# A change to a kernel

A Trainium2 kernel in Tile. Each change is traced through the code before it is run; then its result is given, and at the end why.

## The kernel

This version passes the check below. Parts that the changes do not touch are left out, as marked.

~~~python
from contextlib import ExitStack
from itertools import groupby
import concourse.bass as bass
import concourse.tile as tile
from concourse import mybir
from concourse._compat import with_exitstack
F32 = mybir.dt.float32
BF16 = mybir.dt.bfloat16
U8 = mybir.dt.uint8
U32 = mybir.dt.uint32
I32 = mybir.dt.int32
AF = mybir.ActivationFunctionType
ALU = mybir.AluOpType
AX = mybir.AxisListType
P = 128
B = 8
S = 128
D = 256
NC = D // P
T = B * S
# ... lines 21 to 27 left out
C_ID, C_LE, C_GT, C_CAUS, C_BO16, C_ONES = 0, 128, 256, 384, 512, 640
C_HM16, C_HM8, C_IOTA, C_COST, C_FREQ, C_NST = 768, 776, 792, 800, 808, 812
# ... lines 30 to 34 left out
def mm(nc, out, pairs):
    for i, (lhsT, rhs) in enumerate(pairs):
        nc.tensor.matmul(out, lhsT, rhs, start=(i == 0), stop=(i == len(pairs) - 1))
class Ctx:
    def __init__(self, nc, tc, a):
        self.nc, self.tc, self.a = nc, tc, a
        self.turn = 0
    def evac(self, out, in_):
        self.turn += 1
        if self.turn % 2:
            self.nc.scalar.copy(out, in_)
        else:
            self.nc.vector.tensor_copy(out, in_)
    def psum(self, shape, dtype, tag, bufs):
        if self.scores:
            tag, bufs = (tag, self.scores[tag]) if tag in self.scores else ("tr", self.scores["tr"])
        return self.ps.tile(list(shape), dtype, tag=tag, name=f"ps_{tag}", bufs=bufs)
    def mmt(self, shape=(P, 512), dtype=F32):
        return self.psum(shape, dtype, "mm", 4)
    def trt(self, shape=(P, 4, P), dtype=F32):
        return self.psum(shape, dtype, "tr", 2)
    def ot(self, shape=(P, D)):
        return self.psum(shape, F32, "o", 2)
    def pot(self):
        return self.psum((P, 4, P), F32, "po", 1)
    def banks(self, scores=None):
        self.bank.close()
        self.turn += 1
        self.scores = scores
        self.ps = self.bank.enter_context(
            self.tc.tile_pool(name=f"ps{self.turn}", bufs=2, space=bass.MemoryType.PSUM, reuse_waits="tile")
# ... lines 66 to 68 left out
    def weights(self, pack, rows=None):
        nc = self.nc
        w = self.wp.tile([P, W_COLS], F32, tag="w", name="w", bufs=2)
        if pack.shape[0] == P:
            nc.sync.dma_start(w[:, 0 : pack.shape[1]], pack)
        else:
            nc.sync.dma_start(w[:, 0 : pack.shape[0]], pack.partition_broadcast(P))
        if rows is not None:
            m = rows.shape[0]
            r = self.wp.tile([P, R_COLS], F32, tag="r", name="r", bufs=2)
            nc.sync.dma_start(r[:, 0:m], rows.partition_broadcast(P))
            return w, r
        return w
    def exp_table(self, keep=True):
        ins = self.nc.scalar.preload_act_table_set("natural_log_exp_and_others")
        if keep:
            self.tc.keep_in_program_order(ins)
    def rsqrt(self, out, x):
        nc = self.nc
        t = self.sm.tile(list(x.shape), F32, name="rs_t", bufs=4)
        nc.scalar.activation(t, x, AF.Ln)
        nc.scalar.activation(out, t, AF.Exp, scale=-0.5)
        nc.vector.tensor_tensor(t, out, out, ALU.mult)
        nc.vector.scalar_tensor_tensor(t, t, -0.5, x, ALU.mult, ALU.mult)
        nc.vector.scalar_tensor_tensor(out, t, 1.5, out, ALU.add, ALU.mult)
    def stream(self, pack):
        w = self.wp.tile([P, ST_COLS], F32, tag="st", name="st", bufs=2)
        self.nc.sync.dma_start(w[:, 0 : pack.shape[1]], pack)
        return w
    def norm(self, bias=None):
        nc, x = self.nc, self.x
        stats = self.sm.tile([P, B, 6], F32, name="ln_stats")
        mv = self.sm.tile([P, B, 2], F32, name="ln_mv")
        rstd = self.sm.tile([P, B], F32, name="ln_rstd")
        for b in range(B):
            nc.vector.bn_stats(stats[:, b, :], x[:, b, :])
            nc.vector.bn_aggr(mv[:, b, :], stats[:, b, :])
        var = self.sm.tile([P, B], F32, name="ln_var")
        nc.vector.tensor_scalar(var, mv[:, :, 1], 1e-05, None, ALU.add)
        self.exp_table()
        self.rsqrt(rstd, var)
        xn = self.xp.tile([P, B, D], F32, name="xn", bufs=1)
        xnT = self.xp.tile([P, NC, T], F32, name="xnT", bufs=1)
        for b in range(B):
            nc.vector.tensor_scalar(
                xn[:, b, :], x[:, b, :], mv[:, b, 0:1], rstd[:, b : b + 1], ALU.subtract, ALU.mult
            )
            if bias is not None:
                nc.gpsimd.tensor_tensor(x[:, b, :], x[:, b, :], bias, ALU.add)
        for g in range(2):
            for c in range(NC):
                pt = self.trt()
                for j in range(4):
                    nc.tensor.transpose(pt[:, j, :], xn[:, 4 * g + j, c * P : (c + 1) * P], self.ident)
                self.evac(xnT[:, c, g * 512 : (g + 1) * 512], pt.rearrange("p j t -> p (j t)"))
        return xn, xnT
    def add_x(self, b, y):
        self.nc.vector.tensor_tensor(self.x[:, b, :], y, self.x[:, b, :], ALU.add)
def tok(b):
    return slice(b * S, (b + 1) * S)
def scores(k, psc, q, kb):
    for r in range(4):
        rows = slice(32 * r, 32 * r + 32)
        rhs = kb[rows]
        n = rhs.shape[1] * rhs.shape[2]
        k.nc.tensor.matmul(psc(r, n), q[rows], rhs, start=True, stop=True)
# ... lines 135 to 138 left out
        pt = k.trt()
# ... lines 140 to 142 left out
def l0_attn(k):
# ... lines 144 to 148 left out
    _, xnT = k.norm(bp)
    H, HD = 16, 16
    with k.tc.tile_pool(name="l0a", bufs=2) as wk_:
        qT = wk_.tile([P, NC, T], F32, name="qT", bufs=1)
        kb = wk_.tile([P, NC, 2, T], F32, name="kb", bufs=1)
# ... lines 154 to 160 left out
        for g in range(2):
            ts_ = slice(g * 512, (g + 1) * 512)
            for o in range(NC):
                pm = k.mmt()
                mm(nc, pm, [(wq[:, c, o * P : (o + 1) * P], xnT[:, c, ts_]) for c in range(NC)])
                nc.scalar.activation(qT[:, o, ts_], pm, AF.Identity, bias=bq[:, o : o + 1])
                pm = k.mmt()
                mm(nc, pm, [(wk[:, c, o * P : (o + 1) * P], xnT[:, c, ts_]) for c in range(NC)])
                nc.scalar.activation(
                    kb[:, o, 0, ts_], pm, AF.Identity, bias=bkm[:, o, 0:1], scale=k.m16[:, 0:1]
# ... lines 171 to 174 left out
        for b in range(B):
            pv = k.ot()
            mm(nc, pv, [(xnT[:, c, tok(b)], wv[:, c, :]) for c in range(NC)])
            for o in range(NC):
                cs = slice(o * P, (o + 1) * P)
                nc.vector.tensor_tensor(
                    va[:, b, 2 * o : 2 * o + 2, :, 0:HD].rearrange("p j r d -> p r j d"),
                    pv[:, cs].rearrange("p (r j d) -> p r j d", r=4, d=HD),
                    bv[:, cs].rearrange("p (r j d) -> p r j d", r=4, d=HD),
                    ALU.add,
                )
        caus = k.c[:, C_CAUS : C_CAUS + P].unsqueeze(1).to_broadcast([P, H, P])
        k.banks({"tr": 2, "po": 1, "o": 1})
# ... lines 188 to 193 stand in the diff
            s = S_[b] = wk_.tile([P, 4, 4, P], F32, name="s", bufs=4)
            sv = s.rearrange("p r g t -> p (r g) t")
            nc.vector.tensor_tensor(sv, psc.rearrange("p r (g t) -> p (r g) t", t=P), caus, ALU.add)
        def less_max(b):
            sv = S_[b].rearrange("p r g t -> p (r g) t")
            mx = k.sm.tile([P, H], F32, name="mx")
            nc.vector.tensor_reduce(mx, sv, AX.X, ALU.max)
            nc.gpsimd.tensor_tensor(sv, sv, mx.unsqueeze(2).to_broadcast([P, H, P]), ALU.subtract)
        def values(b):
            po = PO[b] = k.pot()
            def use(g, pT):
# ... lines 205 to 209 left out
        def exp(b):
            sf = S_[b].rearrange("p r g t -> p (r g t)")
            nc.scalar.activation(sf, sf, AF.Exp, scale=HD**-0.5)
        def copied(b):
            OS[b] = back(k, wk_, PO[b])
        def turn(b):
            PB[b] = back_turned(k, OS[b])
        def divided(b):
            pb = PB[b].rearrange("p g (r e) -> p g r e", e=32)
            rec = k.sm.tile([P, 4, 4], F32, name="rec")
            nc.vector.reciprocal(rec, pb[:, :, :, HD])
# ... lines 221 to 229 left out
        def project(b):
            ov = OB[b].rearrange("p o r j d -> p (o r j d)").rearrange("p (t s) -> p s t", s=2)
            py = PY[b] = k.ot()
            mm(nc, py, [(ov[:, s_, :], wp[:, s_, :]) for s_ in range(2)])
        in_step(
            k, B,
            (3, copied), (3, turn), (0, score), (3, divided), (0, less_max),
# ... lines 237 to 249 left out
def all_turned(k, wk_, src, copies):
    out = []
    for g in range(4):
        pt = k.trt()
        for r in range(4):
            k.nc.tensor.transpose(pt[:, r, :], src(g)[:, r, :], k.ident)
        out.append(wk_.tile([P, 4, P], F32, name="pT", bufs=5))
# ... lines 257 to 267 left out
def in_step(k, n, *stages):
    with k.tc.manual_schedule():
        for t in range(n + max(lag for lag, _ in stages)):
            for lag, f in stages:
                if 0 <= t - lag < n:
                    f(t - lag)
def l0_xattn(k):
# ... lines 275 to 279 left out
    _, xnT = k.norm(r[:, 0:256])
    H, HD = 32, 8
    with k.tc.tile_pool(name="l0x", bufs=2) as wk_, ExitStack() as inner:
        pr = inner.enter_context(k.tc.tile_pool(name="l0xp", bufs=2))
# ... lines 284 to 301 left out
        qT = wk_.tile([P, NC, T], F32, name="qT", bufs=1)
# ... lines 303 to 357 left out
        wk_ = inner.enter_context(k.tc.tile_pool(name="l0xa", bufs=2, reuse_waits="tile"))
        k.banks({"tr": 3, "po": 1})
        SC, PT = {}, {}
        S_, PO, OS, PB, OB, OT, PY = {}, {}, {}, {}, {}, {}, {}
# ... lines 362 to 374 left out
        def score(u):
# ... lines 376 to 388 left out
        def turn_p(u):
# ... lines 390 to 405 left out
        def last(f):
            return lambda u: f(u // NC) if u % NC else None
        def copied(b):
            OS[b] = back(k, wk_, PO[b])
        def turn(b):
            PB[b] = back_turned(k, OS[b])
# ... lines 412 to 439 left out
def l0_ffn(k):
# ... lines 441 to 444 left out
    with k.tc.tile_pool(name="l0f", bufs=2) as wk_:
# ... lines 446 to 461 left out
        wg, wv = (wb[:, m, :].rearrange("p (c n) -> p c n", c=NC) for m in range(2))
        wo = wb[:, 2, :].rearrange("p (c n) -> p c n", c=8)
        for _ in range(4):
            next(pieces)
        x = k.x
        stats = k.sm.tile([P, B, 6], F32, name="ln_stats")
        mv = k.sm.tile([P, B, 2], F32, name="ln_mv")
        rstd = k.sm.tile([P, B], F32, name="ln_rstd")
# ... lines 470 to 474 left out
        xn = k.xp.tile([P, B, D], F32, name="xn", bufs=1)
# ... lines 476 to 484 left out
        nc.vector.tensor_reduce(gx, xn, AX.X, ALU.max, apply_absolute_value=True)
# ... lines 486 to 502 left out
        for b in range(B):
# ... lines 504 to 533 left out
            py = k.ot()
            mm(nc, py, [(hT[:, c, :], wo[:, c, :]) for c in range(8)])
            nc.vector.scalar_tensor_tensor(x[:, b, :], py, gh, x[:, b, :], ALU.mult, ALU.add)
def l1_attn(k):
# ... lines 538 to 541 left out
    H, HD = 16, 16
    with k.tc.tile_pool(name="l1a", bufs=2) as wk_:
# ... lines 544 to 551 left out
        _, xnT = k.norm()
        G = 4
        for b0 in range(0, B, G):
# ... lines 555 to 590 left out
            for i in range(G):
                zT = wk_.tile([P, NC, P], F32, name="zT")
                turned(k, z[:, i, :], lambda g0, m: zT, NC)
                py = k.ot()
                mm(nc, py, [(zT[:, c, :], wof[:, c, :]) for c in range(NC)])
                k.add_x(b0 + i, py)
def folds(k, pool):
# ... lines 598 to 613 left out
    for name, to, wv_at, wo_at, kv in (("p4", k.wvo1, 1536, 2048, KV_ALL), ("p10", k.wvo3, 1280, 1536, KV_HALF)):
        n = max(kv) + 1
        for hg in range(4):
# ... lines 617 to 621 left out
            for g in range(2):
# ... lines 623 to 626 left out
                at = 4 * hg + 2 * g
# ... lines 628 to 641 left out
class Heads:
    def __init__(self, k, wk_, wvo):
        self.k, self.wk, self.wvo = k, wk_, wvo
        self.p, self.pT, self.uT, self.po = {}, {}, {}, {}
    def bank(self, tag, shape=(P, 4, P), bufs=1):
        return self.k.ps.tile(list(shape), F32, tag=tag, name="ps_" + tag, bufs=bufs)
    def sbuf(self, name, bufs=1):
        return self.wk.tile([P, 4, P], F32, name=name, bufs=bufs)
    def turn_p(self, u):
        k = self.k
        pt = self.bank("tr", bufs=2)
        p = self.p.pop(u)
        for j in range(4):
            k.nc.tensor.transpose(pt[:, j, :], p[:, j, :], k.ident)
        self.pT[u] = self.sbuf("pT")
        k.nc.scalar.copy(self.pT[u], pt)
    def mix(self, u):
        k = self.k
        pu = self.bank("u")
        mm(k.nc, pu, [(k.cx[:, u // 4, :], self.pT.pop(u))])
        self.uT[u] = self.sbuf("uT", 2)
        k.nc.scalar.copy(self.uT[u], pu)
    def output(self, u):
        k = self.k
        b, hg = divmod(u, 4)
        if hg == 0:
            self.po[b] = self.bank("o", (P, D), 2)
        uT = self.uT.pop(u)
# ... lines 670 to 673 left out
        if hg == 3:
            k.add_x(b, self.po.pop(b))
def l1_xattn(k):
    nc, a = k.nc, k.a
    HD = 128
# ... lines 679 to 681 left out
    nc.vector.tensor_tensor(gqk, g2[:, 0:1], g2[:, 1:2], ALU.mult)
    with (
        k.tc.tile_pool(name="l1x", bufs=2, reuse_waits="tile") as wk_,
        k.tc.tile_pool(name="l1xw", bufs=1, reuse_waits="tile") as wp,
    ):
        wvo = wp.tile([P, 16, D], F32, name="wvo")
        wkk = wp.tile([P, 4, 512], F32, name="wkk")
        wq = wp.tile([P, 4, NC, 512], F32, name="wq")
        for hg in range(4):
            nc.sync.dma_start(wq[:, hg].rearrange("p c n -> p (c n)"), a["p4"][hg][:, 0:1024])
        for hg in range(4):
# ... lines 693 to 698 stand in the diff
        Q, K, R, QN, KN, QT, KT, SC = ({} for _ in range(8))
        def queries(u):
            b, hg = divmod(u, 4)
            Q[u] = h.bank("q")
            mm(nc, Q[u], [(xnT[:, c, tok(b)], wq[:, hg, c, :]) for c in range(NC)])
        def keys(u):
            b, hg = divmod(u, 4)
            K[u] = h.bank("k")
            mm(nc, K[u], [(k.ctxT[:, b, :], wkk[:, hg, :])])
        def squares(u, of, n):
            if n == 0:
                R[u] = k.sm.tile([P, 2, 4], F32, name="rqk", bufs=3)
            sq = h.sbuf("sq", 2)
            nc.scalar.activation(sq, of[u], AF.Square)
            nc.vector.tensor_reduce(R[u][:, n, :], sq, AX.X, ALU.add)
        def norms(u):
            x = R.pop(u).rearrange("p n j -> p (n j)")
            nc.vector.tensor_scalar(x, x, 1.0 / HD, 1e-05, ALU.mult, ALU.add)
            r = k.sm.tile([P, 2, 4], F32, name="rqk1")
            k.rsqrt(r.rearrange("p n j -> p (n j)"), x)
            for n, (src, dst, name) in enumerate(((Q, QN, "qn"), (K, KN, "kn"))):
                dst[u] = h.sbuf(name)
                nc.vector.tensor_tensor(
                    dst[u], src.pop(u), r[:, n, :].unsqueeze(2).to_broadcast([P, 4, P]), ALU.mult
                )
        def turn(u, src, dst, name):
            pt = h.bank("tr", bufs=2)
            t = src.pop(u)
            for j in range(4):
                nc.tensor.transpose(pt[:, j, :], t[:, j, :], k.ident)
            dst[u] = h.sbuf(name)
            if src is QN:
                nc.scalar.copy(dst[u], pt)
            else:
                nc.scalar.activation(dst[u], pt, AF.Copy, scale=gqk)
        def score(u):
            SC[u] = h.bank("sc")
            for j in range(4):
                mm(nc, SC[u][:, j, :], [(QT[u][:, j, :], KT[u][:, j, :])])
            del QT[u], KT[u]
        def soften(u):
            psc = SC.pop(u)
            mx = k.sm.tile([P, 4], F32, name="mx")
            nc.vector.tensor_reduce(mx, psc, AX.X, ALU.max)
            s = h.p[u] = h.sbuf("s", 3)
            nc.vector.tensor_tensor(s, psc, mx.unsqueeze(2).to_broadcast([P, 4, P]), ALU.subtract)
            nc.scalar.activation(s, s, AF.Exp, scale=HD**-0.5)
            sums = k.sm.tile([P, 4], F32, name="sums")
# ... lines 747 to 757 stand in the diff
    top = k.sm.tile([P, B, 8], F32, name="top")
    idx = k.sm.tile([P, B, 8], U32, name="idx")
    idf = k.sm.tile([P, B, 8], F32, name="idf")
    for b in range(B):
        nc.vector.max(top[:, b, :], probs[:, b, :])
        nc.vector.max_index(idx[:, b, :], top[:, b, :], probs[:, b, :])
    nc.vector.tensor_copy(idf, idx)
    iota = k.c[:, C_IOTA : C_IOTA + 8].unsqueeze(1).to_broadcast([P, B, 8])
    hots = []
    for n in range(2):
        hot = k.sm.tile([P, B, 8], F32, name=f"hot{n}")
        nc.vector.tensor_tensor(hot, iota, idf[:, :, n].unsqueeze(2).to_broadcast([P, B, 8]), ALU.is_equal)
        hots.append(hot)
    return top, hots
def softmax_small(k, lg, probs):
    nc = k.nc
    n = lg.shape[2]
    mx = k.sm.tile([P, B], F32, name="gmx")
    nc.vector.tensor_reduce(mx, lg, AX.X, ALU.max)
    nc.vector.tensor_tensor(lg, lg, mx.unsqueeze(2).to_broadcast([P, B, n]), ALU.subtract)
    nc.scalar.activation(lg, lg, AF.Exp)
    nc.vector.tensor_reduce(mx, lg, AX.X, ALU.add)
    nc.vector.reciprocal(mx, mx)
    nc.vector.tensor_tensor(probs, lg, mx.unsqueeze(2).to_broadcast([P, B, n]), ALU.mult)
# ... lines 782 to 787 stand in the diff
        w = k.moe.tile([P, MOE_COLS], F32, name=f"moe{n}", bufs=1)
        for e in range(EXPERTS):
# ... lines 790 to 863 stand in the diff
    w1, w3 = k.moe_w or moe_weights(k)
    with k.tc.tile_pool(name="l1f", bufs=2, reuse_waits="tile") as wk_:
# ... lines 866 to 906 stand in the diff
        def up(i):
            at = WH[i] = nc.tensor.value_load(whose[0:1, i : i + 1], min_val=0, max_val=(E - 1) * 1024)
            xT = XT.pop(i)
            p1 = bank("h1", (P, I), 2)
            mm(nc, p1, [(xT[:, c, :], w1[:, bass.ds(at + c * I, I)]) for c in range(NC)])
            sl = wk_.tile([P, I], F32, name="sl")
            nc.scalar.activation(sl, p1, AF.Silu)
            p3 = bank("h3", (P, I), 2)
            mm(nc, p3, [(xT[:, c, :], w3[:, bass.ds(at + c * I, I)]) for c in range(NC)])
            H[i] = wk_.tile([P, 4, P], F32, name="h")
            nc.vector.tensor_tensor(H[i].rearrange("p c t -> p (c t)"), p3, sl, ALU.mult)
        def turn(i):
            pt = bank("t", (P, 4, P))
            h = H.pop(i)
            for c in range(4):
                nc.tensor.transpose(pt[:, c, :], h[:, c, :], k.ident)
            HT[i] = wk_.tile([P, 4, P], F32, name="hT")
            nc.scalar.copy(HT[i], pt)
        def down(i):
            at = WH.pop(i)
# ... lines 927 to 948 stand in the diff
    wqkv = w[:, 0:1536].rearrange("p (c n) -> p c n", c=NC)
    wo = w[:, 1536:2048].rearrange("p (c n) -> p c n", c=NC)
    dp = w[:, 2048:2050]
    _, xnT = k.norm()
    with k.tc.tile_pool(name="l2a", bufs=2) as wk_:
        dec = k.sm.tile([P, 2], F32, name="dec")
        nc.scalar.activation(dec, dp, AF.Exp, scale=-1.0)
        nc.vector.tensor_scalar(dec, dec, 1.0, None, ALU.add)
        nc.vector.reciprocal(dec, dec)
        dt_ = wk_.tile([P, NC, B, S], F32, name="dect", bufs=1)
        nst = k.c[:, C_NST : C_NST + S].unsqueeze(1).to_broadcast([P, B, S])
        for o in range(NC):
            nc.vector.tensor_scalar(dt_[:, o, :, :], nst, dec[:, o : o + 1], None, ALU.mult)
        qT = wk_.tile([P, NC, T], F32, name="qT", bufs=1)
        kT = wk_.tile([P, NC, T], F32, name="kT", bufs=1)
        kvT = wk_.tile([P, NC, T], F32, name="kvT", bufs=1)
        for o in range(NC):
            for g in range(2):
                ts_ = slice(g * 512, (g + 1) * 512)
                for n, dst in ((0, qT), (1, kT), (2, kvT)):
                    pm = k.mmt()
                    cs = slice(n * D + o * P, n * D + (o + 1) * P)
                    mm(nc, pm, [(wqkv[:, c, cs], xnT[:, c, ts_]) for c in range(NC)])
                    if n < 2:
                        t = wk_.tile([P, 512], F32, name="t")
                        nc.vector.tensor_scalar(t, pm, 0.0, None, ALU.min)
                        nc.scalar.activation(t, t, AF.Exp)
                        nc.vector.scalar_tensor_tensor(dst[:, o, ts_], pm, 0.0, t, ALU.max, ALU.add)
                    else:
                        nc.vector.tensor_tensor(dst[:, o, ts_], pm, kT[:, o, ts_], ALU.mult)
            rkv = wk_.tile([P, T], F32, name="rkv")
            rks = wk_.tile([P, T], F32, name="rks")
            dd = dt_[:, o, :, :].rearrange("p b s -> p (b s)")
            nc.vector.tensor_tensor_scan(rkv, dd, kvT[:, o, :], 0.0, ALU.mult, ALU.add)
            nc.vector.tensor_tensor_scan(rks, dd, kT[:, o, :], 0.0, ALU.mult, ALU.add)
            nc.gpsimd.tensor_tensor(rks, rks, qT[:, o, :], ALU.mult)
            nc.gpsimd.tensor_tensor(rkv, rkv, qT[:, o, :], ALU.mult)
            for g in range(2):
                ts_ = slice(g * 512, (g + 1) * 512)
                pd = k.mmt()
# ... lines 989 to 993 left out
        for b in range(B):
            py = k.ot()
            mm(nc, py, [(qT[:, c, tok(b)], wo[:, c, :]) for c in range(NC)])
            k.add_x(b, py)
def l2_xattn(k):
# ... lines 999 to 1006 left out
    _, xnT = k.norm(bo)
    H, HD, G = 16, 16, 4
    with k.tc.tile_pool(name="l2x", bufs=2) as wk_, ExitStack() as inner:
        pr = inner.enter_context(k.tc.tile_pool(name="l2xp", bufs=2))
# ... lines 1011 to 1031 left out
        qT = wk_.tile([P, NC, T], F32, name="qT", bufs=1)
# ... lines 1033 to 1073 left out
        wk_ = inner.enter_context(k.tc.tile_pool(name="l2xa", bufs=2, reuse_waits="tile"))
        parts = ((0, SM), (SM, S))
        k.banks({"tr": 2, "po": 2})
        SC, PT = {}, {}
        S_, PO, OS, OB, OT, PY = {}, {}, {}, {}, {}, {}
        act, dve = nc.scalar.copy, nc.vector.tensor_copy
        def score(b):
# ... lines 1081 to 1097 left out
        def turn_p(b):
# ... lines 1099 to 1143 left out
def l2_ffn(k):
    nc, a = k.nc, k.a
    E, R = 6, 16
# ... lines 1147 to 1154 left out
    _, xnT = k.norm(bb)
    pl = k.ot((P, B, E))
    for b in range(B):
        mm(nc, pl[:, b, :], [(xnT[:, c, tok(b)], wr[:, c, :]) for c in range(NC)])
    lg = k.sm.tile([P, B, E], F32, name="lg6")
    nc.vector.tensor_tensor(lg, pl, br.unsqueeze(1).to_broadcast([P, B, E]), ALU.add)
    probs = k.sm.tile([P, B, 8], F32, name="probs")
    nc.vector.memset(probs, -1.0)
    softmax_small(k, lg, probs[:, :, 0:E])
    _, hots = top2(k, probs)
# ... lines 1165 to 1168 left out
    with k.tc.tile_pool(name="l2f", bufs=2) as wk_:
        for b in range(B):
# ... lines 1171 to 1183 left out
            py = k.ot()
            mm(nc, py, [(xnT[:, c, tok(b)], wb[:, c, :]) for c in range(NC)] + [(hT, wB)])
            k.add_x(b, py)
def l3_attn(k):
    nc, a = k.nc, k.a
    H, HD, DI = 64, 64, 4096
    parts = k.tc.dram_tile([3, H, B, S], BF16, name="parts")
    K = 3 + 3 * 2 * B
    with (
        k.tc.tile_pool(name="l3a", bufs=1, reuse_waits="tile") as wk_,
        k.tc.tile_pool(name="l3aw", bufs=1, reuse_waits="tile") as wp,
    ):
        def tile_(shape, name, bufs=1, pool=wk_):
            return pool.tile([P, *shape], F32, name=name, bufs=bufs)
        XZ, WO = {}, {}
        def load(p):
            XZ[p] = tile_([2, NC, 2 * P], "wxz", 3, wp)
            WO[p] = tile_([2, D], "wo", 4, wp)
            st = a["p9s"][p // 2]
            at = p % 2 * 2 * P
# ... lines 1204 to 1220 left out
        _, xnT = k.norm()
        le = k.c[:, C_LE : C_LE + P]
# ... lines 1223 to 1235 left out
        def bank(tag, bufs=2):
            return k.ps.tile([P, 512], F32, tag=tag, name="ps_" + tag, bufs=bufs)
# ... lines 1238 to 1259 left out
        def sums(n):
# ... lines 1261 to 1264 left out
        def decay(n, i):
# ... lines 1266 to 1271 left out
            at = 2 * n + h
# ... lines 1273 to 1275 left out
        def exp(n, h):
            at = 2 * n + h
# ... lines 1278 to 1293 left out
        PY = {}
        def scan(n):
            dtx, ee = DTX.pop(n), EE.pop(n)
            for g in range(2):
                py = PY[n, g] = bank("ty")
# ... lines 1299 to 1305 left out
            YG[n] = tile_([T], "yg", 4)
# ... lines 1307 to 1312 left out
        def gate(n, g):
# ... lines 1314 to 1317 left out
            at = slice(n % 2 * P, n % 2 * P + P)
# ... lines 1319 to 1335 left out
        def output(some, b):
# ... lines 1337 to 1341 left out
        with k.tc.manual_schedule():
            ze, ul = (tile_([2, B, H], "yg", 4) for _ in range(2))
# ... lines 1344 to 1374 left out
            rest = ul.rearrange("p i b h -> p (i b h)")[:, 0:512].rearrange("p (i s) -> p i s", s=S)
# ... lines 1376 to 1486 left out
            pr = bank("ty")
# ... lines 1488 to 1498 left out
def l3_xattn(k):
    nc = k.nc
    HD = 128
    wk_ = k.l3x
# ... lines 1503 to 1507 left out
    _, xnT = k.norm()
    k.banks()
    h = Heads(k, wk_, wvo)
    TT, SC, SUM = {}, {}, {}
    def queries(u):
# ... lines 1513 to 1518 left out
    def score(u):
# ... lines 1520 to 1529 left out
    def soften(u):
        s = h.p[u]
        nc.scalar.activation(s, s, AF.Exp, scale=HD**-0.5)
        sums = k.sm.tile([P, 4], F32, name="sums")
# ... lines 1534 to 1541 left out
def l3_ffn(k):
# ... lines 1543 to 1545 left out
    up = w[:, 256:512]
    sw1, sw2 = w[:, 512:640], w[:, 640:768]
    core = w[:, 768:1280].rearrange("p (c n) -> p c n", c=NC)
# ... lines 1549 to 1557 left out
    _, xnT = k.norm()
# ... lines 1559 to 1561 left out
    pl = k.ot((P, B, 8))
# ... lines 1563 to 1566 left out
    lg = k.sm.tile([P, B, 8], F32, name="lg")
    nc.vector.tensor_tensor(lg, pl, lb.unsqueeze(1).to_broadcast([P, B, 8]), ALU.add)
    probs = k.sm.tile([P, B, 8], F32, name="probs")
    softmax_small(k, lg, probs)
    top, hots = top2(k, probs)
# ... lines 1572 to 1583 left out
    rest = k.sm.tile([P, B, 8], F32, name="rest")
# ... lines 1585 to 1587 left out
    with k.tc.tile_pool(name="l3f", bufs=2) as wk_:
# ... lines 1589 to 1599 left out
        zero = wk_.tile([8, P], F32, name="zero", bufs=1)
# ... lines 1601 to 1630 left out
        for e, hid in enumerate(HID):
            n = hid // P
            for h in range(2):
# ... lines 1634 to 1639 left out
                for i in range(4):
                    b = 4 * h + i
                    py = k.ot((P, P))
# ... lines 1643 to 1647 left out
        for b in range(B):
            pt = k.trt((P, P))
            nc.tensor.transpose(pt, acc[:, b, :], k.ident)
            oT = wk_.tile([P, P], F32, name="oT")
            k.evac(oT, pt)
            py = k.ot()
            mm(nc, py, [(gx[:, c, tok(b)], core[:, c, :]) for c in range(NC)] + [(oT, up)])
            k.add_x(b, py)
LAYERS = [
    l0_attn, l0_xattn, l0_ffn,
# ... lines 1658 to 1662 left out
def decoder(ctx: ExitStack, tc: tile.TileContext, a, out):
    nc = tc.nc
    k = Ctx(nc, tc, a)
    const = ctx.enter_context(tc.tile_pool(name="const", bufs=1))
    k.xp = ctx.enter_context(tc.tile_pool(name="xp", bufs=1))
    k.sm = ctx.enter_context(tc.tile_pool(name="sm", bufs=2))
    k.c = const.tile([P, C_N], F32, name="consts")
    nc.sync.dma_start(k.c, a["consts"])
    k.x = const.tile([P, B, D], F32, name="x")
    for g in range(2):
        nc.scalar.dma_start(k.x[:, 4 * g : 4 * g + 4, :], a["x"][4 * g : 4 * g + 4].rearrange("b s d -> s b d"))
    k.ident = k.c[:, C_ID : C_ID + P]
    k.ones = k.c[:, C_ONES : C_ONES + P]
    k.ident_b = const.tile([P, P], BF16, name="ident_b")
    nc.vector.tensor_copy(k.ident_b, k.ident)
    small = const.tile([P, 3], F32, name="small")
    for i, value in enumerate((1e-05, 1e-06, 1.5707963267948966)):
        nc.gpsimd.memset(small[:, i : i + 1], value)
    k.eps5, k.eps6, k.half_pi = (small[:, i : i + 1] for i in range(3))
    masks = const.tile([P, 6], F32, name="masks")
    k.m16, k.m8 = masks[:, 0:2], masks[:, 2:6]
    for m, at in ((k.m16, C_HM16), (k.m8, C_HM8)):
        n = m.shape[1]
        nc.vector.tensor_reduce(m, k.c[:, at : at + 4 * n].rearrange("p (r j) -> p j r", j=n), AX.X, ALU.add)
    k.bank = ctx.enter_context(ExitStack())
    k.banks()
    k.ctxT = const.tile([P, B, S], F32, name="ctxT")
# ... lines 1690 to 1699 stand in the diff
    with tc.tile_pool(name="start", bufs=1) as start:
        rows = start.tile([2 * B, 2 * B, S], BF16, name="less_own_rows")
        nc.gpsimd.tensor_scalar(
# ... lines 1703 to 1711 stand in the diff
    k.wqk3 = tc.dram_tile([P, NC, 16, P], F32, name="wqk3")
    with tc.tile_pool(name="mask", bufs=1) as start:
        mu = start.tile([P, B, S], U8, name="mu")
        nc.gpsimd.dma_start(
            mu.rearrange("p b s -> p (b s)"), a["mask_BxS2_bf1"].rearrange("b s -> (b s)").partition_broadcast(P)
        )
        nc.vector.tensor_copy(k.mb, mu)
        nc.vector.tensor_reduce(k.anyk, k.mb, AX.X, ALU.max)
        nc.vector.tensor_scalar(k.mb, k.mb, 1.0, -NEG, ALU.subtract, ALU.mult)
    if l0_ffn not in LAYERS:
        with tc.tile_pool(name="folds", bufs=2) as pool:
            for _ in folds(k, pool):
                pass
    homes = {l1_xattn: "moe", l1_ffn: "moe", l3_attn: None, l3_xattn: "wp2", l3_ffn: "wp2"}
    homes.update({f: "wp1" for f in (l2_attn, l2_xattn, l2_ffn)})
    for home, some in groupby(LAYERS, lambda f: homes.get(f, "wp0")):
        with ExitStack() as pools:
            if home == "wp2":
                k.l3x = pools.enter_context(tc.tile_pool(name="l3x", bufs=2, reuse_waits="tile"))
            if home:
                bufs = 1 if home == "moe" else 2
                pool = pools.enter_context(tc.tile_pool(name=home, bufs=bufs, reuse_waits="tile"))
                if home == "moe":
                    k.moe, k.moe_w = pool, None
# ... lines 1736 to 1742 left out
def _arrays(i):
    import numpy as np
    f32 = np.float32
    def rows(m):
        n = m.shape[0] // P
        return m.reshape(n, P, -1).transpose(1, 0, 2).reshape(P, -1)
    def pack(*parts):
        return np.ascontiguousarray(np.concatenate(parts, 1))
    def below(m):
        return np.concatenate([m, np.zeros((P - m.shape[0], m.shape[1]), m.dtype)])
    def cols(v):
        return v.reshape(-1, P).T
    a = {n: i[n] for n in ("x", "ctx_1024", "fside_BxSx2_0")}
    a["mask_BxS2_bf1"] = np.ascontiguousarray(i["mask_BxS2_bf1"]).view(np.uint8)
    at = np.arange(P)
# ... lines 1758 to 1867 left out
    ex = range(8)
# ... lines 1869 to 1892 left out
~~~

## The check

Each version is built for the chip and then run in the instruction-level simulator with its race detector on. The run must end, and the outputs must be finite and agree with the reference within bounds. A version can fail by a data race, a semaphore race, a deadlock, NaN or inf, wrong values, a read of memory that it has not written, or a refusal by the build. The simulator fills memory that was never written with NaN and refuses most reads of bytes that still belong to an earlier tile. Tile gives a tile its slot at its first write; tiles of one tag take their slots in the order in which the code first writes them, while other ready work may be reordered; a deadlock over slots is found when the kernel is built. The race detector takes semaphore waits and drains, with what follows from them, as order. Queue order serves between TensorE's matmuls and transposes, except in the row-tile case below; on another engine it does not order a compute instruction's write after an earlier compute instruction's read, whatever the distance. It also counts as data races, when nothing orders them, two engines on one PSUM bank and 32-partition quadrant, reads included; two matmuls from different row tiles of one tiling mode into one bank and quadrant; and two Pool instructions in which different Q7 cores both read or both write the same 16 partitions, the cores being counted from each operand's start partition. A wait on an engine's compute instruction covers its earlier compute instructions. Most reads of SBUF or PSUM bytes last written under another tensor's name are refused, padding included.

## Change 1, to the kernel above

~~~diff
--- before.py
+++ after.py
@@ -188,6 +188,8 @@
         S_, PO, OS, PB, OB, PY = {}, {}, {}, {}, {}, {}
         act = nc.scalar.copy
         def score(b):
+            if b == 2:
+                clear_rows(k)
             psc = k.sct()
             for o in range(NC):
                 scores(k, lambda r, n: psc[:, r, o * 256 : o * 256 + n], qT[:, o, tok(b)], kb[:, o, :, tok(b)])
@@ -693,6 +695,7 @@
             nc.sync.dma_start(wkk[:, hg, :], a["p4"][hg][:, 1024:1536])
         nc.sync.dma_start(wvo, k.wvo1)
         k.moe_w = moe_weights(k)
+        k.route = route = Route(k, lambda: h.bank("o", (P, 512), 2))
         _, xnT = k.norm()
         k.banks()
         h = Heads(k, wk_, wvo)
@@ -747,11 +750,16 @@
             nc.vector.tensor_reduce(sums, s, AX.X, ALU.add)
             nc.vector.reciprocal(sums, sums)
             nc.gpsimd.tensor_tensor(s, s, sums.unsqueeze(2).to_broadcast([P, 4, P]), ALU.mult)
+        def last(f):
+            return lambda u: f(u // 4) if u % 4 == 3 else None
         in_step(
             k, 4 * B,
-            (0, queries), (2, soften), (0, lambda u: squares(u, Q, 0)), (3, h.turn_p), (0, keys),
-            (0, lambda u: squares(u, K, 1)), (1, lambda u: turn(u, QN, QT, "qT")), (0, norms),
-            (1, lambda u: turn(u, KN, KT, "kT")), (3, h.mix), (4, h.output), (1, score),
+            (5, last(route.stats)), (6, last(route.logits)), (7, last(route.rank)),
+            (0, queries), (2, soften), (0, lambda u: squares(u, Q, 0)), (7, last(route.send)),
+            (3, h.turn_p), (0, keys), (6, last(route.caps)),
+            (0, lambda u: squares(u, K, 1)), (1, lambda u: turn(u, QN, QT, "qT")), (5, last(route.rows)), (0, norms),
+            (1, lambda u: turn(u, KN, KT, "kT")), (6, last(route.choose)), (3, h.mix), (5, last(route.turn)),
+            (4, h.output), (1, score),
         )
 def top2(k, probs):
     nc = k.nc
@@ -782,6 +790,12 @@
 EXPERTS, CHOICES = 8, 2
 BLOCKS = (CHOICES * T + EXPERTS * (P - 1)) // P
 MOE_COLS = EXPERTS * 1024
+ROW = D + 2
+def clear_rows(k):
+    n = k.rows_in.shape[0] // P
+    k.nc.gpsimd.dma_start(
+        k.rows_in.rearrange("(n p) d -> p n d", p=P), k.zero_rows.unsqueeze(1).to_broadcast([P, n, ROW])
+    )
 def moe_weights(k):
     ws = []
     for n in range(2):
@@ -790,74 +804,157 @@
             k.nc.sync.dma_start(w[:, e * 1024 : (e + 1) * 1024], k.a["p5"][e][:, n * 1024 : (n + 1) * 1024])
         ws.append(w)
     return ws
-def places(k, pool, hots):
-    nc = k.nc
-    E = EXPERTS
-    def small(name, shape, dtype=F32):
-        return pool.tile([P, *shape], dtype, name=name, bufs=1)
-    m = small("m_to", (B, E))
-    nc.vector.tensor_tensor(m, hots[0], hots[1], ALU.add)
-    before = small("m_before", (B + 1, E))
-    nc.vector.memset(before[:, 0, :], 0.0)
-    for b in range(B):
-        nc.vector.tensor_tensor(before[:, b + 1, :], before[:, b, :], m[:, b, :], ALU.add)
-    pr = k.ot((P, B * E + E))
-    mm(
-        nc, pr[:, 0 : B * E],
-        [
-            (k.c[:, C_LE : C_LE + P], m.rearrange("p b e -> p (b e)")),
-            (k.ones, before[:, 0:B, :].rearrange("p b e -> p (b e)")),
-        ],
-    )
-    mm(nc, pr[:, B * E :], [(k.ones, before[:, B, :])])
-    iota = k.c[:, C_IOTA : C_IOTA + 8]
-    full = small("m_full", (8,))
-    nc.vector.tensor_scalar(full, iota, float(P), None, ALU.mult)
-    more = small("m_more", (E, 8))
-    nc.vector.tensor_tensor(
-        more,
-        pr[:, B * E :].unsqueeze(2).to_broadcast([P, E, 8]),
-        full.unsqueeze(1).to_broadcast([P, E, 8]),
-        ALU.is_gt,
-    )
-    n = small("m_n", (E,))
-    nc.vector.tensor_reduce(n, more, AX.X, ALU.add)
-    ends = small("m_ends", (E,))
-    ones = k.ones[:, 0:E]
-    nc.vector.tensor_tensor_scan(ends, ones, n, 0.0, ALU.mult, ALU.add)
-    first = small("m_first", (E,))
-    nc.vector.tensor_tensor(first, ends, n, ALU.subtract)
-    nc.vector.tensor_scalar(first, first, float(P), -1.0, ALU.mult, ALU.add)
-    at = small("m_at", (B, E))
-    nc.vector.tensor_tensor(
-        at,
-        pr[:, 0 : B * E].rearrange("p (b e) -> p b e", e=E),
-        first.unsqueeze(1).to_broadcast([P, B, E]),
-        ALU.add,
-    )
-    place = small("m_place", (CHOICES, B))
-    for c in range(CHOICES):
-        t = small(f"m_t{c}", (B, E))
-        nc.vector.tensor_tensor(t, at, hots[c], ALU.mult)
-        nc.vector.tensor_reduce(place[:, c, :], t, AX.X, ALU.add)
-    idx = small("m_idx", (CHOICES, B), U32)
-    nc.vector.tensor_copy(idx, place)
-    count = small("m_count", (BLOCKS,))
-    nc.vector.tensor_tensor_scan(
-        count, k.ones[:, 0:BLOCKS], k.ones[:, 0:BLOCKS], -1.0, ALU.mult, ALU.add
-    )
-    past = small("m_past", (BLOCKS, E))
-    nc.vector.tensor_tensor(
-        past,
-        count.unsqueeze(2).to_broadcast([P, BLOCKS, E]),
-        ends.unsqueeze(1).to_broadcast([P, BLOCKS, E]),
-        ALU.is_ge,
-    )
-    nc.vector.tensor_reduce(count, past, AX.X, ALU.add)
-    nc.vector.tensor_scalar(count, count, float(E - 1), 1024.0, ALU.min, ALU.mult)
-    whose = small("m_whose", (BLOCKS,), I32)
-    nc.vector.tensor_copy(whose, count)
-    return idx, whose
+class Route:
+    def __init__(self, k, bank):
+        nc, E = k.nc, EXPERTS
+        self.k, self.bank = k, bank
+        self.sent = []
+        self.wg = self.tile("wgate", [NC, E])
+        nc.sync.dma_start(self.wg, k.a["p5g"].rearrange("p (c n) -> p c n", c=NC))
+        self.le, self.all = (self.tile(n, [P], BF16) for n in ("le_b", "ones_b"))
+        nc.gpsimd.tensor_copy(self.le, k.c[:, C_LE : C_LE + P])
+        nc.gpsimd.tensor_copy(self.all, k.ones)
+        self.before = self.tile("before", [B + 1, E], BF16)
+        nc.gpsimd.memset(self.before[:, 0, :], 0.0)
+        at = self.tile("at", [2])
+        nc.vector.tensor_reduce(at[:, 0:1], k.c[:, C_GT : C_GT + P], AX.X, ALU.add)
+        nc.vector.tensor_scalar(at[:, 0:1], at[:, 0:1], 2.0, 1.0, ALU.mult, ALU.add)
+        nc.vector.tensor_scalar(at[:, 1:2], at[:, 0:1], 1.0, None, ALU.add)
+        self.at = at
+        self.first = self.tile("e_first", [8])
+        nc.vector.tensor_scalar(self.first, k.c[:, C_IOTA : C_IOTA + 8], float(T), -1.0, ALU.mult, ALU.add)
+        self.v = {}
+    def tile(self, name, shape, dtype=F32, bufs=1):
+        return self.k.moe.tile([P, *shape], dtype, name="rt_" + name, bufs=bufs)
+    def stats(self, b):
+        k, nc = self.k, self.k.nc
+        st, mv, var = self.tile("st", [6]), self.tile("mv", [2], bufs=2), self.tile("var", [1], bufs=2)
+        nc.vector.bn_stats(st, k.x[:, b, :])
+        nc.vector.bn_aggr(mv, st)
+        nc.vector.tensor_scalar(var, mv[:, 1:2], 1e-05, None, ALU.add)
+        rstd = self.tile("rstd", [1], bufs=2)
+        self.v[b] = mv, rstd
+        k.rsqrt(rstd, var)
+    def rows(self, b):
+        mv, rstd = self.v[b]
+        k, nc = self.k, self.k.nc
+        xr = self.tile("xr", [CHOICES, ROW], bufs=2)
+        nc.vector.tensor_scalar(xr[:, 0, 0:D], k.x[:, b, :], mv[:, 0:1], rstd, ALU.subtract, ALU.mult)
+        self.v[b] = xr
+    def turn(self, b):
+        k, nc, xr = self.k, self.k.nc, self.v[b]
+        nc.gpsimd.tensor_copy(xr[:, 1, 0:D], xr[:, 0, 0:D])
+        bank = self.bank()
+        pt = bank[:, 0:D].rearrange("p (c t) -> p c t", c=NC)
+        for c in range(NC):
+            nc.tensor.transpose(pt[:, c, :], xr[:, 0, c * P : (c + 1) * P], k.ident)
+        xT = self.tile("xT", [NC, P])
+        nc.scalar.copy(xT, pt)
+        self.v[b] = xr, xT, bank
+    def logits(self, b):
+        k, nc = self.k, self.k.nc
+        xr, xT, bank = self.v[b]
+        pl = bank[:, D : D + 8]
+        mm(nc, pl, [(xT[:, c, :], self.wg[:, c, :]) for c in range(NC)])
+        ex = self.tile("ex", [8])
+        nc.scalar.activation(ex, pl, AF.Exp, scale=1.0 / 15.0)
+        self.v[b] = xr, bank, pl, ex
+    def caps(self, b):
+        nc = self.k.nc
+        xr, bank, pl, cap = self.v[b]
+        top = self.tile("top", [8])
+        nc.vector.tensor_scalar(cap, cap, 1.0, None, ALU.add)
+        nc.vector.reciprocal(cap, cap)
+        nc.vector.tensor_scalar(cap, cap, -60.0, 30.0, ALU.mult, ALU.add)
+        nc.vector.max(top, cap)
+        nc.vector.tensor_scalar(cap, cap, top[:, 0:1], None, ALU.subtract)
+        sums = self.tile("sums", [1])
+        nc.scalar.activation(cap, cap, AF.Exp, accum_out=sums)
+        self.v[b] = xr, bank, cap, sums
+    def choose(self, b):
+        k, nc = self.k, self.k.nc
+        xr, bank, e, sums = self.v[b]
+        nc.vector.reciprocal(sums, sums)
+        nc.vector.tensor_scalar(e, e, sums, None, ALU.mult)
+        top, idx, idf = self.tile("top", [8]), self.tile("idx", [8], U32), self.tile("idf", [8])
+        nc.vector.max(top, e)
+        nc.vector.max_index(idx, top, e)
+        nc.vector.tensor_copy(idf, idx)
+        iota = k.c[:, C_IOTA : C_IOTA + 8]
+        hots = self.tile("hots", [CHOICES, 8])
+        for c in range(CHOICES):
+            nc.vector.tensor_scalar(hots[:, c, :], iota, idf[:, c : c + 1], None, ALU.is_equal)
+        m = self.tile("m", [8], BF16)
+        nc.vector.tensor_tensor(m, hots[:, 0, :], hots[:, 1, :], ALU.add)
+        nc.vector.tensor_tensor(self.before[:, b + 1, :], self.before[:, b, :], m, ALU.add)
+        nc.vector.tensor_copy(xr[:, :, D], top[:, 0:CHOICES])
+        self.v[b] = xr, bank, hots, m
+    def rank(self, b):
+        nc = self.k.nc
+        xr, bank, hots, m = self.v[b]
+        pr = bank[:, D + 8 : D + 16]
+        mm(nc, pr, [(self.le, m), (self.all, self.before[:, b, :])])
+        if b == B - 1:
+            self.total = bank[:, D + 16 : D + 24]
+            mm(nc, self.total, [(self.all, self.before[:, B, :])])
+        at, place, idx = self.tile("place_of", [8]), self.tile("place", [CHOICES]), self.tile("to", [CHOICES], U32, 2)
+        t = self.tile("t", [CHOICES, 8])
+        nc.vector.tensor_tensor(at, pr, self.first, ALU.add)
+        nc.vector.tensor_tensor(t, hots, at.unsqueeze(1).to_broadcast([P, CHOICES, 8]), ALU.mult)
+        nc.vector.tensor_reduce(place, t, AX.X, ALU.add)
+        nc.vector.tensor_copy(idx, place)
+        self.v[b] = xr, idx
+    def send(self, b):
+        k = self.k
+        xr, idx = self.v.pop(b)
+        for c in range(CHOICES):
+            k.nc.gpsimd.tensor_scalar(xr[:, c, D + 1 :], self.at[:, c : c + 1], float(2 * b * S), None, ALU.add)
+            ins = k.nc.gpsimd.indirect_dma_start(
+                out=k.rows_in,
+                out_offset=bass.IndirectOffsetOnAxis(ap=idx[:, c : c + 1], axis=0),
+                in_=xr[:, c, :],
+                in_offset=None,
+            )
+            for other in self.sent:
+                k.tc.declare_no_dep(ins.ins, other.ins, reason="rows go to different places")
+            self.sent.append(ins)
+    def blocks(self):
+        k, nc, E = self.k, self.k.nc, EXPERTS
+        iota = k.c[:, C_IOTA : C_IOTA + 8]
+        full = self.tile("full", [8])
+        nc.vector.tensor_scalar(full, iota, float(P), None, ALU.mult)
+        n_of = self.tile("n_of", [E])
+        nc.vector.tensor_copy(n_of, self.total)
+        more = self.tile("more", [E, 8])
+        nc.vector.tensor_tensor(
+            more, n_of.unsqueeze(2).to_broadcast([P, E, 8]), full.unsqueeze(1).to_broadcast([P, E, 8]), ALU.is_gt
+        )
+        n = self.tile("n", [E])
+        nc.vector.tensor_reduce(n, more, AX.X, ALU.add)
+        ends = self.tile("ends", [E])
+        nc.vector.tensor_tensor_scan(ends, k.ones[:, 0:E], n, 0.0, ALU.mult, ALU.add)
+        number = self.tile("number", [BLOCKS])
+        nc.vector.tensor_tensor_scan(
+            number, k.ones[:, 0:BLOCKS], k.ones[:, 0:BLOCKS], -1.0, ALU.mult, ALU.add
+        )
+        past = self.tile("past", [BLOCKS, E])
+        of_blocks = ends.unsqueeze(1).to_broadcast([P, BLOCKS, E])
+        nc.vector.tensor_tensor(past, number.unsqueeze(2).to_broadcast([P, BLOCKS, E]), of_blocks, ALU.is_ge)
+        count, start = self.tile("count", [BLOCKS]), self.tile("begin", [BLOCKS])
+        nc.vector.tensor_reduce(count, past, AX.X, ALU.add)
+        nc.vector.tensor_tensor(past, past, of_blocks, ALU.mult)
+        nc.vector.tensor_reduce(start, past, AX.X, ALU.max)
+        nc.vector.tensor_tensor(start, number, start, ALU.subtract)
+        nc.vector.scalar_tensor_tensor(start, count, float(T // P), start, ALU.mult, ALU.add)
+        nc.vector.tensor_scalar(start, start, float(E * T // P), float(P), ALU.min, ALU.mult)
+        p = self.tile("p", [1])
+        nc.vector.tensor_reduce(p, k.c[:, C_GT : C_GT + P], AX.X, ALU.add)
+        nc.vector.tensor_scalar(start, start, p, None, ALU.add)
+        take, whose = self.tile("take", [BLOCKS], U32), self.tile("whose", [BLOCKS], I32)
+        nc.vector.tensor_copy(take, start)
+        nc.vector.tensor_scalar(count, count, float(E - 1), 1024.0, ALU.min, ALU.mult)
+        nc.vector.tensor_copy(whose, count)
+        return take, whose
 def l1_ffn(k):
     nc, a = k.nc, k.a
     E, I = EXPERTS, 512
@@ -866,41 +963,29 @@
         w2 = wk_.tile([P, MOE_COLS], F32, name="moe2", bufs=1)
         for e in range(E):
             nc.sync.dma_start(w2[:, e * 1024 : (e + 1) * 1024], a["p5"][e][:, 2048:3072])
-        wg = k.sm.tile([P, NC, 8], F32, name="wgate")
-        nc.sync.dma_start(wg, a["p5g"].rearrange("p (c n) -> p c n", c=NC))
-        xn, xnT = k.norm()
-        pl = k.ot((P, B, 8))
-        for b in range(B):
-            mm(nc, pl[:, b, :], [(xnT[:, c, tok(b)], wg[:, c, :]) for c in range(NC)])
-        lg = k.sm.tile([P, B, 8], F32, name="lg")
-        nc.scalar.activation(lg, pl, AF.Tanh, scale=1.0 / 30.0)
-        nc.vector.tensor_scalar(lg, lg, 30.0, None, ALU.mult)
-        probs = k.sm.tile([P, B, 8], F32, name="probs")
-        softmax_small(k, lg, probs)
-        top, hots = top2(k, probs)
-        idx, whose = places(k, wk_, hots)
-        sent = []
-        for c in range(CHOICES):
+        if k.route is None:
+            k.route = r = Route(k, lambda: k.mmt())
+            k.exp_table()
             for b in range(B):
-                ins = nc.gpsimd.indirect_dma_start(
-                    out=k.rows_in,
-                    out_offset=bass.IndirectOffsetOnAxis(ap=idx[:, c, b : b + 1], axis=0),
-                    in_=xn[:, b, :],
-                    in_offset=None,
-                )
-                for other in sent:
-                    k.tc.declare_no_dep(ins.ins, other.ins, reason="rows go to different places")
-                sent.append(ins)
+                for stage in (r.stats, r.rows, r.turn, r.logits, r.caps, r.choose, r.rank, r.send):
+                    stage(b)
+        take, whose = k.route.blocks()
         k.banks()
-        XT, H, HT = {}, {}, {}
+        XS, XT, H, HT, sent = {}, {}, {}, {}, []
         def bank(tag, shape, bufs=1):
             return k.ps.tile(list(shape), F32, tag=tag, name="ps_" + tag, bufs=bufs)
         def fetch(i):
-            xs = wk_.tile([P, D], F32, name="xs", bufs=4)
-            nc.sync.dma_start(xs, k.rows_in[i * P : (i + 1) * P, :])
+            xs = XS[i] = wk_.tile([P, ROW], F32, name="xs", bufs=6)
+            nc.gpsimd.indirect_dma_start(
+                out=xs,
+                out_offset=None,
+                in_=k.rows_in,
+                in_offset=bass.IndirectOffsetOnAxis(ap=take[:, i : i + 1], axis=0),
+            )
+        def turn_x(i):
             pt = bank("x", (P, NC, P))
             for c in range(NC):
-                nc.tensor.transpose(pt[:, c, :], xs[:, c * P : (c + 1) * P], k.ident)
+                nc.tensor.transpose(pt[:, c, :], XS[i][:, c * P : (c + 1) * P], k.ident)
             XT[i] = wk_.tile([P, NC, P], F32, name="xT")
             nc.vector.tensor_copy(XT[i], pt)
         WH = {}
@@ -927,22 +1012,28 @@
             hT = HT.pop(i)
             py = bank("y", (P, D))
             mm(nc, py, [(hT[:, c, :], w2[:, bass.ds(at + c * D, D)]) for c in range(4)])
-            y = wk_.tile([P, D], F32, name="y")
-            nc.vector.tensor_copy(y, py)
-            nc.sync.dma_start(k.rows_out[i * P : (i + 1) * P, :], y)
-        in_step(k, BLOCKS, (2, turn), (1, up), (0, fetch), (2, down))
+            xs = XS.pop(i)
+            to = wk_.tile([P, 1], U32, name="to")
+            nc.gpsimd.tensor_copy(to, xs[:, D + 1 : D + 2])
+            y = wk_.tile([P, D], F32, name="y", bufs=3)
+            nc.vector.tensor_scalar(y, py, xs[:, D : D + 1], None, ALU.mult)
+            ins = nc.gpsimd.indirect_dma_start(
+                out=k.rows_out,
+                out_offset=bass.IndirectOffsetOnAxis(ap=to[:, 0:1], axis=0),
+                in_=y,
+                in_offset=None,
+            )
+            for other in sent:
+                k.tc.declare_no_dep(ins.ins, other.ins, reason="places differ, but for the first, which none reads")
+            sent.append(ins)
+        in_step(k, BLOCKS, (3, turn), (2, up), (0, fetch), (1, turn_x), (3, down))
         for b in range(B):
+            y2 = wk_.tile([P, CHOICES, D], F32, name="y2", bufs=8)
+            (nc.sync, nc.scalar)[b % 2].dma_start(
+                y2, k.rows_out[1 + CHOICES * b * S : 1 + CHOICES * (b + 1) * S, :].rearrange("(p c) d -> p c d", c=CHOICES)
+            )
             for c in range(CHOICES):
-                yg = wk_.tile([P, D], F32, name="yg", bufs=8)
-                nc.gpsimd.indirect_dma_start(
-                    out=yg,
-                    out_offset=None,
-                    in_=k.rows_out,
-                    in_offset=bass.IndirectOffsetOnAxis(ap=idx[:, c, b : b + 1], axis=0),
-                )
-                nc.vector.scalar_tensor_tensor(
-                    k.x[:, b, :], yg, top[:, b, c : c + 1], k.x[:, b, :], ALU.mult, ALU.add
-                )
+                k.add_x(b, y2[:, c, :])
 def l2_attn(k):
     nc, a = k.nc, k.a
     w = k.weights(a["p6"])
@@ -1690,10 +1781,13 @@
     k.cx = const.tile([P, B, P], F32, name="cx")
     nc.scalar.dma_start(k.cx, a["ctx_1024"].rearrange("b s d -> s b d"))
     turned(k, k.cx.rearrange("p b d -> p (b d)"), lambda g, m: k.ctxT[:, g : g + m, :], B)
-    k.rows_in = tc.dram_tile([BLOCKS * P, D], F32, name="rows_in")
-    k.rows_out = tc.dram_tile([BLOCKS * P, D], F32, name="rows_out")
-    zero = const.tile([P, D], F32, name="zero_rows")
-    nc.gpsimd.memset(zero, 0.0)
+    k.rows_in = tc.dram_tile([EXPERTS * T + P, ROW], F32, name="rows_in")
+    k.rows_out = tc.dram_tile([1 + CHOICES * T, D], F32, name="rows_out")
+    k.zero_rows = const.tile([P, ROW], F32, name="zero_rows")
+    nc.gpsimd.memset(k.zero_rows, 0.0)
+    k.route = None
+    if l0_attn not in LAYERS:
+        clear_rows(k)
     k.zero_b = const.tile([P, P], BF16, name="zero_b")
     nc.gpsimd.memset(k.zero_b, 0.0)
     k.less_own = tc.dram_tile([2 * B, 2 * B, S], BF16, name="less_own")
@@ -1703,9 +1797,6 @@
             rows, k.c[0 : 2 * B, C_ID : C_ID + 2 * B].unsqueeze(2).to_broadcast([2 * B, 2 * B, S]), -1.0, None, ALU.mult
         )
         nc.gpsimd.dma_start(k.less_own, rows)
-    nc.gpsimd.dma_start(
-        k.rows_in.rearrange("(n p) d -> p n d", p=P), zero.unsqueeze(1).to_broadcast([P, BLOCKS, D])
-    )
     k.mb = const.tile([P, B, S], F32, name="mb")
     k.anyk = const.tile([P, B], F32, name="anyk")
     k.wvo1, k.wvo3 = (tc.dram_tile([P, 16, D], F32, name=n) for n in ("wvo1", "wvo3"))
~~~

### Trace

1. The hunks in order.
- `score` in `l0_attn`: calls `clear_rows(k)` at `b == 2`, a Pool DMA into `k.rows_in`.
- `l1_xattn`: builds `Route`, whose PSUM comes from `h.bank("o", (P, 512), 2)`.
- `l1_xattn`: eight route stages join `in_step`, active at `u % 4 == 3`.
- `ROW = 258`, `clear_rows`.
- `places` gives way to `Route`: `rt_*` tiles in `k.moe`, scatters into `rows_in`.
- `l1_ffn`: the router goes; `fetch` becomes a gather into `xs` (`bufs=6`); new `turn_x`.
- `down`: scales, scatters into `rows_out`; plain loads `y2` (`bufs=8`).
- `decoder`: `rows_in` is [8320, 258], `rows_out` is [2049, 256], `zero_rows` is [128, 258].
- `decoder`: the old clearing DMA goes.

2. Stage times. Batch b has u = 4b+3. `h.output(u)` (lag 4) calls `add_x(b)` at t = 4b+7. Then `stats`, `rows`, `turn` run at 4b+8, `logits`, `caps`, `choose` at 4b+9, `rank`, `send` at 4b+10. For b = 0 these are 7, 8, 9, 10; for b = 7 they are 35, 36, 37, 38, and the loop has t up to 32+7-1 = 38. Within one t the tuple order gives stats, rows, turn; logits, caps, choose; rank, send, matching the unpacking of `self.v[b]`. `stats` reads `k.x[:, b, :]` after its final add, and `h` exists by the time the lambda is called.

3. Slots of tag "o", two of them. `self.po[b]` is taken at u = 4b, t = 4b+4, and freed by `add_x` at 4b+7. The route tile R[b] is first written at 4b+8 and last read in `rank` at 4b+10. First writes: po0 (4), R0 (8, `route.turn` stands before `h.output`), po1 (8), R1 (12), po2 (12), on to R7 (36). Can a third tile be wanted while two live? R1 needs R0 gone (t = 10) or po1 gone (t = 11), and po2 needs the other; both releases are issued earlier than t = 12. R7 is read last by `tensor_copy(n_of, self.total)` in `blocks()`, and no "o" tile follows. There is no slot cycle.

4. Banks. q, k, sc, u take one each, tr two, o two: 8. The route tile is 512 × 4 = 2048 bytes, one bank, which the 256-column tile already occupied through padding.

5. Groups inside R[b]. Transposes write columns 0–255, `pl` 256–263, `pr` 264–271, `total` 272–279. The Trainium skill, "PSUM — Partial Sum Buffer", states that a first matmul clears the written-bits of the bank but not its data, and warns against two open groups. Each `mm` here issues start to stop back to back, so no group is open when the next begins. `total` starts after `pr` has stopped, and `pr` keeps its data for `tensor_tensor(at, pr, ...)`. The ScalarE reads (`copy(xT, pt)`, the Exp of `pl`), the VectorE read of `pr` and the matmuls share one tile, and Tile orders two engines on one bank within a tile.

6. Arithmetic. 30·tanh(l/30) = 30 − 60/(e^(l/15)+1), which is `scale=1.0 / 15.0`, add 1, reciprocal, `-60.0, 30.0`. The softmax follows with `accum_out=sums`. `before` and `m` are BF16 and hold integers up to 8, exactly; the matmul operands `le`, `all`, `m`, `before` are all BF16 with fp32 PSUM output. `tensor_tensor(self.before[:, b + 1, :], ...)` is an elementwise add, not an accumulating instruction; whether the builder objects to it is not shown.

7. Places. `first` = 1024e − 1 and `pr` is the inclusive count, the same sum as the old code used with its −1. A token picks two different experts, so an expert gets at most 1024 rows: places run from 1024e to 1024e+1023, all distinct, at most 8191. That supports `declare_no_dep` in `send`. The return place is `at[:, c]` + 256b with `at` = 2p+1, 2p+2, if the row sum of `C_GT` is p. The lines that build `C_GT` are left out; were the sum 127−p, both uses would still cover the range, though the return rows would be mirrored.

8. Is `xr` fully written before the scatter? `[0, 0:D]` by `rows`, `[1, 0:D]` by the Pool copy, `[:, D]` by `choose`, `[c, D+1:]` by `send`: all 258 columns of both choices. With `bufs=2`, xr[b+2] at t = 4b+16 waits for the scatters of t = 4b+10. The Pool instructions all span 128 partitions from partition 0, so each Q7 core keeps its own 16.

9. Blocks. `BLOCKS` = (2048 + 1016)//128 = 23. With n = 2 for every expert, ends = 2, 4, …, 16. Block 0: count 0, start 0. Block 5: count 2, largest passed end 4, start (16+1)·128 = 2176, the second block of expert 2. Block 22: count 8, min(64+6, 64)·128 = 8192, rows 8192–8319, inside the tensor. The comparison with `full` yields n up to 8, enough for 1024 rows. `whose` is at most 7168 = (E−1)·1024.

10. Is every gathered row written? `clear_rows` covers 8320/128 = 65 groups, all rows, and its source `zero_rows` is memset whole. The DMA has 8320 runs of 1032 bytes on the Pool queue. The Trainium skill, "Debugging Trainium Hangs", names too many descriptors for the Pool carveout as a hang cause without giving a count. The old clear had 2944 runs, so this remains an unquantified risk. The scatters follow the clear, and the gathers follow the scatters, through dependencies on the tile `rows_in`, since only scatter-to-scatter edges are removed.

11. Scatter into `rows_out`. Real rows carry 1 + 2(128b+p) + c, covering 1 to 2048 once each, which is what `y2` reads with `(p c) d`. Padding rows carry weight 0 and place 0, and y = 0 there. So row 0 is written by several lanes of one DMA and by several DMAs. The Trainium skill, "DMA: Bandwidth & Descriptors", warns that with repeated indices one writer's data lands; every writer holds zero and `y2` starts at row 1. Do these writes race? They truly overlap, and the order between them is removed on purpose by `declare_no_dep(..., reason="places differ, but for the first, which none reads")` for every pair in `sent`. Whether the detector exempts a declared pair is not stated in the check's description. The passing version declared only disjoint pairs, so it gives no evidence either way.

12. `xs` lives from `fetch` (lag 0) to `down` (lag 3): four live, six slots. `XT` is written at lag 1 after `up` has read the previous one. PSUM in `l1_ffn`: x, h1 twice, h3 twice, t, y = 7. The Pool copy into `to` and the scale by `xs[:, D : D + 1]` read SBUF only.

13. SBUF per partition in `l1_ffn`, in KiB: x, xn, xnT 24; ctxT, cx, mb 12; constants about 5; w1, w3, w2 96; xs about 6, xT 2, sl, h, hT 12, y 3, y2 16; route tiles about 8; `sm` about 10. That is about 195 of 208. In `l1_xattn`: 41 + 64 + 40 weights + about 24 work + 8 + `sm`, near 188.

14. Weighing. Slots, banks, indices, coverage and space close on printed lines. The riskiest new access is the overlapping write of row 0 of `rows_out` (step 11), a possible data race, answered by the `declare_no_dep` line that names exactly this overlap; the values are unaffected. The large clearing DMA ranks second. No fault is certain, so the forecast is a pass, with a data race as the likeliest alternative.

Verdict before the run: it passes the check (chance of passing: 57 in 100).

### Result

The version failed with a data race.

~~~text
RaceCondition: Single-core race (core 0)
WRITE(rows_out_99) without proper synchronization with prior op WRITE(rows_out_99) that updates DMASW1_49 to 80, but this WRITE only waited on DMASW1_49 >= 64. Both are SDMA packets (numbered per (queue, engine) ring, over the whole run, in the order their producers registered them): prior is packets on SWDGE queue 0 (qPoolDynamic) engines 8,9,10,11,12,13,14,15 (#33 on engine 0); current is packet #35 on SWDGE queue 0 (qPoolDynamic) engine 15: one is a single packet on engine 15 and the other is sprayed over several engines, of which that one is not known to move, alone, the bytes both touch,  [cut]
Prior Instruction I-6692 :  PL DMACopy wait:S[Pool_49]>=158 out=[dt.float32@rows_out_99_set:[[256, 2049], [1, 256]]] in=[dt.float32@y_6688_set:[[256, 128], [1, 256]], dt.uint32@to_6686_set:[[1, 128], [1, 1]], R[Pool_last_index_6690]] queue=qPoolDynamic mode=Copy oob_is_err=True cce_op=AluOpType.bypass single_packet=False ant_dge_precooked=False  update:S[DMASW1_49]+=16
Current Instruction I-6739 :  PL DMACopy wait:S[Pool_49]>=159 out=[dt.float32@rows_out_99_set:[[256, 2049], [1, 256]]] in=[dt.float32@y_6735_set:[[256, 128], [1, 256]], dt.uint32@to_6733_set:[[1, 128], [1, 1]], R[Pool_last_index_6737]] queue=qPoolDynamic mode=Copy oob_is_err=True cce_op=AluOpType.bypass single_packet=False ant_dge_precooked=False  update:S[DMASW3_49]+=16
~~~

## Trying a fix

Step 11 found this fault: I-6692 and I-6739 are unordered scatters into `rows_out_99` from `y_6688` and `y_6735`, padding sharing row 0; the current write waited for `DMASW1_49` 64, not 80 (message cut). Distinct rows for padding keep the scatters unordered and end repeated indices within one scatter.

~~~diff
--- before.py
+++ after.py
@@ -819,5 +819,5 @@
         at = self.tile("at", [2])
         nc.vector.tensor_reduce(at[:, 0:1], k.c[:, C_GT : C_GT + P], AX.X, ALU.add)
-        nc.vector.tensor_scalar(at[:, 0:1], at[:, 0:1], 2.0, 1.0, ALU.mult, ALU.add)
+        nc.vector.tensor_scalar(at[:, 0:1], at[:, 0:1], 2.0, float(BLOCKS * P), ALU.mult, ALU.add)
         nc.vector.tensor_scalar(at[:, 1:2], at[:, 0:1], 1.0, None, ALU.add)
         self.at = at
@@ -948,5 +948,5 @@
         nc.vector.scalar_tensor_tensor(start, count, float(T // P), start, ALU.mult, ALU.add)
         nc.vector.tensor_scalar(start, start, float(E * T // P), float(P), ALU.min, ALU.mult)
-        p = self.tile("p", [1])
+        p = self.lane = self.tile("p", [1])
         nc.vector.tensor_reduce(p, k.c[:, C_GT : C_GT + P], AX.X, ALU.add)
         nc.vector.tensor_scalar(start, start, p, None, ALU.add)
@@ -1015,5 +1015,7 @@
             xs = XS.pop(i)
             to = wk_.tile([P, 1], U32, name="to")
-            nc.gpsimd.tensor_copy(to, xs[:, D + 1 : D + 2])
+            place = xs[:, D + 1 : D + 2]
+            nc.vector.scalar_tensor_tensor(place, k.route.lane, float(i * P), place, ALU.add, ALU.max)
+            nc.gpsimd.tensor_copy(to, place)
             y = wk_.tile([P, D], F32, name="y", bufs=3)
             nc.vector.tensor_scalar(y, py, xs[:, D : D + 1], None, ALU.mult)
@@ -1025,5 +1027,5 @@
             )
             for other in sent:
-                k.tc.declare_no_dep(ins.ins, other.ins, reason="places differ, but for the first, which none reads")
+                k.tc.declare_no_dep(ins.ins, other.ins, reason="rows go to different places")
             sent.append(ins)
         in_step(k, BLOCKS, (3, turn), (2, up), (0, fetch), (1, turn_x), (3, down))
@@ -1031,5 +1033,8 @@
             y2 = wk_.tile([P, CHOICES, D], F32, name="y2", bufs=8)
             (nc.sync, nc.scalar)[b % 2].dma_start(
-                y2, k.rows_out[1 + CHOICES * b * S : 1 + CHOICES * (b + 1) * S, :].rearrange("(p c) d -> p c d", c=CHOICES)
+                y2,
+                k.rows_out[BLOCKS * P + CHOICES * b * S : BLOCKS * P + CHOICES * (b + 1) * S, :].rearrange(
+                    "(p c) d -> p c d", c=CHOICES
+                ),
             )
             for c in range(CHOICES):
@@ -1783,5 +1788,5 @@
     turned(k, k.cx.rearrange("p b d -> p (b d)"), lambda g, m: k.ctxT[:, g : g + m, :], B)
     k.rows_in = tc.dram_tile([EXPERTS * T + P, ROW], F32, name="rows_in")
-    k.rows_out = tc.dram_tile([1 + CHOICES * T, D], F32, name="rows_out")
+    k.rows_out = tc.dram_tile([BLOCKS * P + CHOICES * T, D], F32, name="rows_out")
     k.zero_rows = const.tile([P, ROW], F32, name="zero_rows")
     nc.gpsimd.memset(k.zero_rows, 0.0)
~~~

Padding in block i takes rows 128i to 128i+127, all below 2944; real rows take 2944 to 4991 once each, and the maximum picks the right one because cleared rows carry 0. No two writes share a row, within or across scatters, so the declared independence holds. SBUF does not grow; `rows_out` becomes [4992, 256]. The remaining risk is a wrong value or an ordering fault after the scatters, hidden until now; a pass is likely. Chance of passing: 84 in 100.

The patched version passed the check.

The run confirms that the check accepts the scatters with padding in rows of its own, and that the values still agree; the patched version was not run on a chip. The patch cures the overlap, repeated indices within one scatter included, and keeps the declaration, so scatters of neighbouring blocks stay unordered; those farther apart were ordered all along, through the slots of `to`. It gives up DRAM, as `rows_out` grows from 2049 to 4992 rows, and adds a VectorE instruction per block. That lanes get distinct numbers rests on `C_GT`, whose lines are left out.

## Why change 1 failed

The rule of the check decides: semaphore waits and drains, with what follows from them, count as order, and a declaration supplies neither. `declare_no_dep` is sound only where the rows really differ or other waits order the pair. Sharing a queue does not help either: within one ring a write after an earlier write is not ordered, and nothing is ordered across engines.

The message names no row; it is row 0, as the patched version keeps the real places but for an offset, moves only the padding apart, and passes. The 23 blocks gather 2944 rows, 2048 of them real, so 896 padding rows remain; at most 128 fit in a block, so at least seven scatters wrote row 0. `to` has two slots, by the `bufs=2` of its pool, and the Pool copy into a slot waits for the scatter that read it before; that orders scatters two or more apart and leaves neighbouring blocks unordered. The waits in the message, for `Pool_49` 158 and 159, fit two neighbours.

Before the change the same declaration stood on `rows_in`, where distinct places protected it, and `rows_out` was written in disjoint slices. In the failing version every writer of row 0 holds zero and `y2` starts at row 1, so by the code its values do not depend on the order (not run on a chip).

The trace in hindsight. Step 11 found the overlap, "They truly overlap, and the order between them is removed on purpose", then left it open: "Whether the detector exempts a declared pair is not stated". Step 14 treated the race as "answered by the `declare_no_dep` line". That assumed, unchecked, that a declaration to the scheduler also excuses the pair at run time. The check's text lists what counts as order, and a declaration is not on the list; here it only takes a wait away.

Step 14 was right to call the race "possible", but could have said more. Counting the padding rows makes a shared row 0 certain for any input; the race needs, in addition, two such scatters in neighbouring blocks. That count was open to the trace from its own step 9.

Step 12 is wrong that the scale by `xs[:, D : D + 1]` reads SBUF only: its input `py` lies in PSUM, which VectorE may read, so nothing fails by it. Step 14 is wrong that the indices close on printed lines: by step 7 the return rows rest on `C_GT`, whose lines are left out. The second risk, the large DMA of `clear_rows`, stands unchanged in the patched version, which passes the check.

To carry over. When a change puts `declare_no_dep` between indirect scatters, work out the destination index of every lane, padding rows included. If two of the DMAs share a row, even one that nothing reads, and no other wait orders them, the removed wait leaves a write-write race for this check.
